# A change to a kernel

A Trainium2 kernel in raw Bass. Each change is traced through the code before it is run; then its result is given, and at the end why.

## The inputs

From the reference program:

~~~python
kernel_name = 'mk_rec_standalone_d1_rec_r8_1d18ba'
~~~

The reference program's inputs, by name, type and shape:

~~~text
r_X: int32 [2048, 39]
L0_rec_emb_table: float32 [39000, 64]
L0_rec_WQ: float32 [3, 64, 64]
L0_rec_WK: float32 [3, 64, 64]
L0_rec_WV: float32 [3, 64, 64]
L0_rec_WR: float32 [3, 64, 64]
L0_rec_W1: float32 [2496, 512]
L0_rec_b1: float32 [512]
L0_rec_W2: float32 [512, 256]
L0_rec_b2: float32 [256]
L0_rec_W3: float32 [256, 1]
L0_rec_b3: float32 [1]
L0_rec_Wlin: float32 [2496, 1]
~~~

## The kernel

This version passes the check below.

~~~python
from contextlib import ExitStack
import concourse.bass as bass
from concourse import mybir
F32 = mybir.dt.float32
F32R = mybir.dt.float32r
I32 = mybir.dt.int32
ALU = mybir.AluOpType
ACTF = mybir.ActivationFunctionType
AX = mybir.AxisListType
def autoint(nc, X, table, WQ, WK, WV, WR, W1, b1, W2, b2, W3, b3, Wlin, out):
    BATCH, F = X.shape
    VOCAB = table.shape[0] // F
    D = table.shape[1]
    L = WQ.shape[0]
    H = 2
    DH = D // H
    N1, N2 = W1.shape[1], W2.shape[1]
    TB = 128
    TILES = BATCH // TB
    NP = TB // 2
    UP = 4
    C = UP * F
    UL = NP // UP
    NU = L * UL
    SL = 4
    GROUPS = NU // SL
    XC = NP * F
    FC = (F + 1) // 2
    LASTW = (F - 2 * (FC - 1)) * D
    BK = 4
    NB = FC // BK
    HF = H * F
    KR = 64 + F
    W = 512
    KC = N1 // 128
    ctx = ExitStack()
    with ctx:
        def sb(name, shape, dt=F32):
            return ctx.enter_context(nc.sbuf_tensor(name, shape, dt))
        def bank(name):
            return ctx.enter_context(nc.psum_tensor(name, [128, W], F32))
        def sem(name):
            return ctx.enter_context(nc.semaphore(name))
        ident = sb("ident", [128, 128])
        ones = sb("ones", [128, 2, DH])
        ones_c = sb("ones_c", [128, 1])
        sel_f = sb("sel_f", [40, UP, KR])
        sel = sb("sel", [40, UP * KR], F32R)
        w_in = sb("w_in", [D, 2 * L, D])
        wT = sb("wT", [D, 2 * L, D])
        w_all = sb("w_all", [128, L, 4 * 128])
        w_grp = sb("w_grp", [128, GROUPS, 4 * 128])
        w_y = sb("w_y", [128, 2 * 128])
        w_r = sb("w_r", [128, 128])
        w1 = sb("w1", [128, FC, N1])
        w2 = sb("w2", [128, KC, N2])
        b1_b = sb("b1_b", [128, N1])
        b2_b = sb("b2_b", [128, N2])
        w3_b = sb("w3_b", [128, N2])
        b3_b = sb("b3_b", [128, 1])
        wl_in = sb("wl_in", [F, 2, D])
        wl = sb("wl", [128, F])
        idx_in = sb("idx_in", [128, TILES, F], I32)
        f_off = sb("f_off", [128, F], I32)
        idx = sb("idx", [128, TILES * F], I32)
        idx_t = sb("idx_t", [128, F], I32)
        emb = sb("emb", [128, F * D])
        embT = sb("embT", [128, FC, TB])
        xs = sb("xs", [128, (L + 1) * XC])
        x_bd = sb("x_bd", [128, 2, UP, KR])
        yv = sb("yv", [128, 2, UP, HF + D])
        v_sb = sb("v_sb", [128, SL, UP, D])
        s_sb = sb("s_sb", [KR, 2, UP, HF])
        p_sb = sb("p_sb", [KR, 2, UP, H, F])
        mx = sb("mx", [HF, 2 * UP])
        mhl = sb("mhl", [40, HF], F32R)
        rden = sb("rden", [128, C])
        att = sb("att", [128, C])
        pre = sb("pre", [128, SL, C])
        prod = sb("prod", [128, NP, F])
        red = sb("red", [128, TILES * NP])
        h1 = sb("h1", [128, N1])
        h1T = sb("h1T", [128, KC, 128])
        h2 = sb("h2", [128, N2])
        h2w = sb("h2w", [128, N2])
        dnn = sb("dnn", [128, TILES])
        att_o = sb("att_o", [128, TILES])
        dnn_o = sb("dnn_o", [128, TILES])
        tot = sb("tot", [128, TILES])
        y_out = sb("y_out", [TILES, 128])
        Yb, Tb, Ob, Hb = (bank(n) for n in ("Yb", "Tb", "Ob", "Hb"))
        SV = [ctx.enter_context(nc.psum_tensor(n, [128, 2 * W], F32)) for n in ("SV0", "SV1")]
        PW = HF + D
        TRB = [Tb, Yb, SV[0]]
        def sv_view(slot, rows, lo, hi):
            return SV[slot][rows, :].rearrange("q (b w) -> q b w", w=W)[:, :, 0:2 * PW].rearrange(
                "q b (p c) -> q b p c", c=PW)[:, :, :, lo:hi]
        def sv_at(slot, p, rows, lo, hi):
            at = (p // 2) * W + (p % 2) * PW
            return SV[slot][rows, at + lo:at + hi]
        ld_w = sem("ld_w")
        ld_i = sem("ld_i")
        ld_d = sem("ld_d")
        pre_pool = sem("pre_pool")
        pre_dve = sem("pre_dve")
        pre_pe = sem("pre_pe")
        weights_ready = sem("weights_ready")
        idx_ready = sem("idx_ready")
        gathered = sem("gathered")
        tr_ps = sem("tr_ps")
        embT_ready = sem("embT_ready")
        l1_ps = sem("l1_ps")
        h1_ready = sem("h1_ready")
        h1T_ps = sem("h1T_ps")
        h1T_ready = sem("h1T_ready")
        l2_ps = sem("l2_ps")
        x0_ready = sem("x0_ready")
        h_free = sem("h_free")
        lin_free = sem("lin_free")
        idx_copied = sem("idx_copied")
        red_done = sem("red_done")
        dchain = sem("dchain")
        pe_passed = sem("pe_passed")
        pool_passed = sem("pool_passed")
        x_copied = sem("x_copied")
        w_ready = sem("w_ready")
        y_ps = sem("y_ps")
        y_ready = sem("y_ready")
        s_ps = sem("s_ps")
        s_ready = sem("s_ready")
        t_ps = sem("t_ps")
        m_ready = sem("m_ready")
        mt_ps = sem("mt_ps")
        hi_ready = sem("hi_ready")
        mhl_ready = sem("mhl_ready")
        e_ps = sem("e_ps")
        p_ready = sem("p_ready")
        o_ps = sem("o_ps")
        rden_ready = sem("rden_ready")
        att_ready = sem("att_ready")
        pre_ready = sem("pre_ready")
        x_new = sem("x_new")
        fin_pe = sem("fin_pe")
        fin_dve = sem("fin_dve")
        fin_act = sem("fin_act")
        stored = sem("stored")
        LD_W = 16 * (2 + 2 * L + 2 * L + 2)
        LD_D = 16 * 7
        block = ctx.enter_context(nc.Block())
        def each_group(eng, tile, step, last):
            for s in range(SL):
                step(tile, 0, s, 0)
            with eng.Fori(1, GROUPS) as g:
                for s in range(SL):
                    step(tile, g, s, 1)
            for s in range(SL):
                step(tile, None, s, 2)
                last(s)
        def w_count(tile, g, k):
            return (tile * GROUPS + g) * 2 + k
        def has(part, s, k):
            return (part == 0 and s - k >= 0) or part == 1 or (part == 2 and s - k < 0)
        def count(tile, g, part, s, k):
            return tile * NU + (NU if part == 2 else g * SL) + s - k + 1
        @block.sync
        def _(sp):
            sp.dma_start(idx_in[:], X.rearrange("(t p) f -> p t f", p=TB)).then_inc(ld_i, 16)
            sp.dma_start(w_in[:, 0:L, :], WQ.rearrange("l d c -> d l c")).then_inc(ld_w, 16)
            sp.dma_start(w_in[:, L:2 * L, :], WK.rearrange("l d c -> d l c")).then_inc(ld_w, 16)
            sp.wait_ge(pre_pool, 1)
            for l in range(L):
                for e in range(2):
                    lo = 64 * e
                    sp.dma_start(w_all[lo:lo + D, l, 256 + lo:256 + lo + D], WR[l]).then_inc(ld_w, 16)
                    sp.dma_start(w_all[lo:lo + D, l, 384:384 + D], WV[l]).then_inc(ld_w, 16)
            for e in range(2):
                sp.dma_start(wl_in[:, e, :], Wlin.rearrange("(f d) o -> f (d o)", f=F)).then_inc(ld_w, 16)
            sp.dma_start(w1[:, 0:FC - 1, :],
                         W1[0:(FC - 1) * 128, :].rearrange("(c p) n -> p c n", p=128)).then_inc(ld_d, 16)
            sp.dma_start(w1[0:LASTW, FC - 1, :], W1[(FC - 1) * 128:, :]).then_inc(ld_d, 16)
            sp.dma_start(w2[:], W2.rearrange("(c p) n -> p c n", p=128)).then_inc(ld_d, 16)
            sp.dma_start(b1_b[:], b1[None, :].to_broadcast([128, N1])).then_inc(ld_d, 16)
            sp.dma_start(b2_b[:], b2[None, :].to_broadcast([128, N2])).then_inc(ld_d, 16)
            sp.dma_start(w3_b[:], W3.rearrange("n o -> o n").to_broadcast([128, N2])).then_inc(ld_d, 16)
            sp.dma_start(b3_b[:], b3[None, :].to_broadcast([128, 1])).then_inc(ld_d, 16)
            sp.wait_ge(fin_act, 1)
            sp.dma_start(out.rearrange("(t p) o -> t (p o)", p=128), y_out[:]).then_inc(stored, 16)
            sp.wait_ge(stored, 16)
        @block.gpsimd
        def _(pool):
            nc.gpsimd.memset(w_all[:], 0.0).then_inc(pre_pool, 1)
            nc.gpsimd.iota(f_off[:], pattern=[[VOCAB, F]], base=0, channel_multiplier=0).then_inc(pre_pool, 1)
            nc.gpsimd.memset(ident[:], 0.0).then_inc(pre_pool, 1)
            nc.gpsimd.memset(sel_f[:], 0.0).then_inc(pre_pool, 1)
            pool.wait_ge(pre_pool, 4)
            nc.gpsimd.affine_select(out=ident[:], in_=ident[:], compare_op=ALU.not_equal, fill=1.0, base=0,
                                    pattern=[[-1, 128]], channel_multiplier=1).then_inc(pre_pool, 1)
            for part, row0 in enumerate((0, 32)):
                for e in range(2):
                    cols = sel_f[:, :, 64 * e:64 * e + F]
                    done = nc.gpsimd.affine_select(out=cols, in_=cols, compare_op=ALU.not_equal, fill=-1.0, base=-row0 - e,
                                                   pattern=[[-2, UP], [0, F]], channel_multiplier=1)
                done.then_inc(pre_pool, 1)
                if part == 0:
                    pool.wait_ge(pre_pool, 6)
            def gather():
                for f in range(F):
                    nc.gpsimd.indirect_dma_start(
                        out=emb[:, f * D:(f + 1) * D], out_offset=None, in_=table,
                        in_offset=bass.IndirectOffsetOnAxis(ap=idx_t[:, f:f + 1], axis=0),
                    ).then_inc(gathered, 16)
            pool.wait_ge(idx_ready, 1)
            nc.gpsimd.tensor_copy(idx_t[:], idx[:, 0:F]).then_inc(idx_copied, 1)
            pool.wait_ge(idx_copied, 1)
            gather()
            def lin(tile):
                pool.wait_ge(x_new, tile * NU + NU)
                nc.gpsimd.tensor_tensor(prod[:], xs[:, L * XC:(L + 1) * XC].rearrange("p (n f) -> p n f", f=F),
                                        wl[:, None, :].to_broadcast([128, NP, F]), ALU.mult).then_inc(lin_free, 1)
            with pool.Fori(0, TILES - 1) as tile:
                pool.wait_ge(tr_ps, (tile + 1) * NB)
                nc.gpsimd.tensor_copy(idx_t[:], idx[:, bass.ds((tile + 1) * F, F)]).then_inc(idx_copied, 1)
                pool.wait_ge(idx_copied, tile + 2)
                pool.sem_inc(pool_passed, 1)
                gather()
                lin(tile)
            lin(TILES - 1)
        @block.tensor
        def _(pe):
            pe.wait_ge(pre_pool, 5)
            pe.wait_ge(ld_w, LD_W)
            for k in range(2 * L):
                nc.tensor.transpose(Yb[0:D, k * D:(k + 1) * D], w_in[:, k, :], ident[0:D, 0:D])
            nc.tensor.transpose(Tb[0:128, 0:F], wl_in[:].rearrange("f e d -> f (e d)"),
                                ident[0:F, 0:F]).then_inc(pre_pe, 1)
            pe.wait_ge(pre_dve, 1)
            for l in range(L):
                for h in range(H):
                    for e in range(2):
                        last = nc.tensor.matmul([SV[1], SV[0]][h][64 * e:64 * e + D, l * D:(l + 1) * D],
                                                wT[DH * h:DH * (h + 1), l, :],
                                                wT[DH * h:DH * (h + 1), L + l, :], start=True, stop=True)
            last.then_inc(pre_pe, 1)
            def embed(tile):
                pe.wait_ge(gathered, (tile + 1) * (16 * F))
                for k in range(NB):
                    if k >= 3:
                        pe.wait_ge(embT_ready, tile * NB + (k - 2))
                    for c in range(BK):
                        n = k * BK + c
                        w = LASTW if n == FC - 1 else 128
                        last = nc.tensor.transpose(TRB[k % 3][0:w, c * 128:(c + 1) * 128],
                                                   emb[:, n * 128:n * 128 + w], ident[:])
                    last.then_inc(tr_ps, 1)
                pe.wait_ge(h_free, tile + 1)
                pe.wait_ge(embT_ready, (tile + 1) * NB)
                for n in range(FC):
                    w = LASTW if n == FC - 1 else 128
                    last = nc.tensor.matmul(Hb[:], embT[0:w, n, :], w1[0:w, n, :], start=(n == 0), stop=(n == FC - 1))
                last.then_inc(l1_ps, 1)
            def step(tile, g, s, part):
                def cnt(k):
                    return count(tile, g, part, s, k)
                if has(part, s, 3):
                    pe.wait_ge(p_ready, cnt(3))
                    pe.sem_inc(pe_passed, 1)
                elif has(part, s, 1):
                    pe.wait_ge(y_ready, cnt(1))
                    pe.sem_inc(pe_passed, 1)
                if has(part, s, 2):
                    pe.wait_ge(m_ready, cnt(2))
                    nc.tensor.transpose(Hb[0:2 * UP, 0:HF], mx[:], ident[0:HF, 0:HF]).then_inc(mt_ps, 1)
                if has(part, s, 1):
                    pe.wait_ge(x_copied, cnt(1))
                    for p in range(UP):
                        last = nc.tensor.matmul(sv_at((s - 1) % 2, p, slice(0, KR), 0, PW),
                                                x_bd[:, (s - 1) % 2, p, :], yv[:, (s - 1) % 2, p, :],
                                                start=(p % 2 == 0), stop=(p % 2 == 1), skip_group_check=True)
                    last.then_inc(s_ps, 1)
                if has(part, s, 0):
                    if s == 0:
                        pe.wait_ge(w_ready, w_count(tile, g, 1))
                    for h in range(H):
                        last = nc.tensor.matmul(Yb[:, h * C:(h + 1) * C], w_y[:, h * 128:(h + 1) * 128],
                                                xs[:, bass.ds((g * SL + s) * C, C)], start=True, stop=True)
                    last.then_inc(y_ps, 1)
                if has(part, s, 2):
                    pe.wait_ge(mhl_ready, cnt(2))
                    for p in range(UP):
                        last = nc.tensor.matmul(sv_at(s % 2, p, slice(0, KR), 0, HF), sel[:, p * KR:(p + 1) * KR],
                                                mhl[:], start=False, stop=True, skip_group_check=True)
                    last.then_inc(e_ps, 1)
                if has(part, s, 1):
                    pe.wait_ge(s_ready, cnt(1))
                    for p in range(UP):
                        last = nc.tensor.transpose(Tb[0:HF, p * 128:p * 128 + KR], s_sb[:, (s - 1) % 2, p, :],
                                                   ident[0:KR, 0:KR])
                    last.then_inc(t_ps, 1)
                if has(part, s, 3):
                    if part == 1 or has(part, s, 4):
                        pe.wait_ge(pre_ready, cnt(4))
                    if part == 1 and s < 3:
                        at = (g * SL + (s - 3)) * C
                    else:
                        at = ((NU if part == 2 else g * SL) + s - 3) * C
                    if s == 3 and part < 2:
                        pe.wait_ge(w_ready, w_count(tile, g, 2))
                    nc.tensor.matmul(Ob[:, 2 * C:3 * C], w_r[:], xs[:, bass.ds(at, C)], start=True, stop=True)
                    for e in range(2):
                        for h in range(H):
                            po = 64 * e + DH * h
                            nc.tensor.matmul(Ob[po:po + DH, C:2 * C], ones[0:KR, e, :], p_sb[:, (s - 3) % 2, :, h, :],
                                             start=True, stop=True)
                    for p in range(UP):
                        for e in range(2):
                            for h in range(H):
                                lo, po = 64 * e, 64 * e + DH * h
                                last = nc.tensor.matmul(Ob[po:po + DH, p * F:(p + 1) * F],
                                                        v_sb[lo:lo + F, (s - 3) % SL, p, DH * h:DH * (h + 1)],
                                                        p_sb[lo:lo + F, (s - 3) % 2, p, h, :],
                                                        start=True, stop=True)
                    last.then_inc(o_ps, 1)
            def tile_body(tile):
                embed(tile)
                pe.wait_ge(x0_ready, tile + 1)
                pe.sem_inc(pe_passed, 1)
                def last(s):
                    if s == 0:
                        pe.wait_ge(h1_ready, tile + 1)
                        for k in range(KC):
                            t = nc.tensor.transpose(Yb[:, k * 128:(k + 1) * 128], h1[:, k * 128:(k + 1) * 128], ident[:])
                        t.then_inc(h1T_ps, 1)
                    if s == 1:
                        pe.wait_ge(h1T_ready, tile + 1)
                        for k in range(KC):
                            t = nc.tensor.matmul(Hb[:, 0:N2], h1T[:, k, :], w2[:, k, :], start=(k == 0), stop=(k == KC - 1))
                        t.then_inc(l2_ps, 1)
                each_group(pe, tile, step, last)
            pe.wait_ge(weights_ready, 1)
            pe.wait_ge(ld_d, LD_D)
            with pe.Fori(0, TILES) as tile:
                tile_body(tile)
            pe.wait_ge(red_done, TILES)
            for t in range(TILES):
                for e in range(2):
                    lo = 64 * e
                    last = nc.tensor.matmul(Yb[lo:lo + NP, t:t + 1], red[lo:lo + D, t * NP:(t + 1) * NP],
                                            ones_c[lo:lo + D, :], start=True, stop=True)
            last.then_inc(fin_pe, 1)
            pe.wait_ge(fin_dve, 2)
            nc.tensor.transpose(Tb[0:TILES, 0:128], tot[:], ident[:]).then_inc(fin_pe, 1)
        @block.scalar
        def _(act):
            def step(tile, g, s, part):
                def cnt(k):
                    return count(tile, g, part, s, k)
                if has(part, s, 1):
                    act.wait_ge(s_ps, cnt(1))
                    nc.scalar.copy(s_sb[:, (s - 1) % 2, :, :].rearrange("q (b p) c -> q b p c", p=2),
                                   sv_view((s - 1) % 2, slice(0, KR), 0, HF)).then_inc(s_ready, 1)
                    nc.scalar.copy(v_sb[0:KR, (s - 1) % SL, :, :].rearrange("q (b p) c -> q b p c", p=2),
                                   sv_view((s - 1) % 2, slice(0, KR), HF, PW))
                if has(part, s, 0):
                    act.wait_ge(y_ps, cnt(0))
                    nc.scalar.copy(yv[:, s % 2, :, 0:HF].rearrange("q p (h f) -> q h p f", h=H),
                                   Yb[:, 0:H * C].rearrange("q (h p f) -> q h p f", h=H, p=UP)).then_inc(y_ready, 1)
                if has(part, s, 2):
                    act.wait_ge(e_ps, cnt(2))
                    nc.scalar.activation(p_sb[:, s % 2, :, :, :].rearrange("q (b p) h f -> q b p (h f)", p=2),
                                         sv_view(s % 2, slice(0, KR), 0, HF), ACTF.Exp).then_inc(p_ready, 1)
                if has(part, s, 4):
                    act.wait_ge(pre_ready, cnt(4))
                    if part == 1:
                        at = (g * SL + (s - 4 + UL)) * C
                    else:
                        at = ((NU if part == 2 else 0) + s - 4 + UL) * C
                    nc.scalar.activation(xs[:, bass.ds(at, C)], pre[:, s, :], ACTF.Relu).then_inc(x_new, 1)
            with act.Fori(0, TILES) as tile:
                for k in range(NB):
                    act.wait_ge(tr_ps, tile * NB + (k + 1))
                    src = TRB[k % 3]
                    if k == NB - 1:
                        n = BK - 1
                        nc.scalar.copy(embT[:, k * BK:k * BK + n, :].rearrange("q c b -> q (c b)"), src[:, 0:n * 128])
                        nc.scalar.copy(embT[0:LASTW, k * BK + n, :], src[0:LASTW, n * 128:W]).then_inc(embT_ready, 1)
                    else:
                        nc.scalar.copy(embT[:, k * BK:(k + 1) * BK, :].rearrange("q c b -> q (c b)"),
                                       src[:, 0:W]).then_inc(embT_ready, 1)
                act.wait_ge(lin_free, tile + 1)
                def last(s):
                    if s == 0:
                        act.wait_ge(h1T_ps, tile + 1)
                        nc.scalar.activation(h1T[:].rearrange("q k b -> q (k b)"), Yb[:], ACTF.Relu).then_inc(h1T_ready, 1)
                each_group(act, tile, step, last)
            act.wait_ge(fin_pe, 2)
            nc.scalar.activation(y_out[:], Tb[0:TILES, 0:128], ACTF.Sigmoid).then_inc(fin_act, 1)
        @block.vector
        def _(dve):
            nc.vector.memset(x_bd[:], 0.0)
            nc.vector.memset(mhl[:].bitcast(F32), 0.0)
            nc.vector.memset(ones[:], 0.0).then_inc(h_free, 1)
            dve.wait_ge(h_free, 1)
            dve.wait_ge(ld_i, 16)
            dve.wait_ge(pre_pool, 7)
            nc.vector.tensor_tensor(idx[:].rearrange("q (t f) -> q t f", f=F), idx_in[:],
                                    f_off[:, None, :].to_broadcast([128, TILES, F]), ALU.add).then_inc(idx_ready, 1)
            nc.vector.memset(ones_c[:], 1.0)
            for e in range(2):
                nc.vector.memset(ones[64 * e:64 * e + 32, e, :], 1.0)
                nc.vector.memset(ones[64 * e + 32:64 * e + F, e, :], 1.0)
            nc.vector.tensor_copy(sel[:], sel_f[:].rearrange("q p j -> q (p j)")).then_inc(lin_free, 1)
            dve.wait_ge(pre_pe, 1)
            nc.vector.tensor_copy(wl[:], Tb[:, 0:F])
            nc.vector.tensor_copy(wT[:].rearrange("q k d -> q (k d)"), Yb[0:D, 0:2 * L * D]).then_inc(pre_dve, 1)
            dve.wait_ge(pre_pe, 2)
            for e in range(2):
                lo = 64 * e
                for h in range(H):
                    last = nc.vector.tensor_copy(
                        w_all[lo:lo + D, :, h * 128 + lo:h * 128 + lo + D],
                        [SV[1], SV[0]][h][lo:lo + D, 0:L * D].rearrange("q (l d) -> q l d", l=L))
            last.then_inc(dchain, 1)
            dve.wait_ge(dchain, 1)
            for l in range(L):
                n = GROUPS // L
                last = nc.vector.tensor_copy(w_grp[:, l * n:(l + 1) * n, :],
                                             w_all[:, l:l + 1, :].to_broadcast([128, n, 512]))
            last.then_inc(weights_ready, 1)
            dve.wait_ge(weights_ready, 1)
            dve.wait_ge(ld_d, LD_D)
            def step(tile, g, s, part):
                def cnt(k):
                    return count(tile, g, part, s, k)
                if has(part, s, 4):
                    dve.wait_ge(o_ps, cnt(4))
                if part < 2:
                    if s == 0:
                        nc.vector.tensor_copy(w_y[:], w_grp[:, bass.ds(g, 1), 0:256].rearrange(
                            "q g c -> q (g c)")).then_inc(w_ready, 1)
                    if s == 3:
                        nc.vector.tensor_copy(w_r[:], w_grp[:, bass.ds(g, 1), 256:384].rearrange(
                            "q g c -> q (g c)")).then_inc(w_ready, 1)
                if has(part, s, 2):
                    dve.wait_ge(mt_ps, cnt(2))
                    nc.vector.tensor_copy(mhl[0:2 * UP, :], Hb[0:2 * UP, 0:HF]).then_inc(hi_ready, 1)
                    dve.wait_ge(hi_ready, cnt(2))
                    nc.vector.tensor_tensor(mhl[32:32 + 2 * UP, :], Hb[0:2 * UP, 0:HF],
                                            mhl[0:2 * UP, :].bitcast(F32), ALU.subtract).then_inc(mhl_ready, 1)
                if part < 2:
                    if s < 2:
                        nc.vector.tensor_copy(yv[:, s, :, HF:HF + D],
                                              w_grp[:, bass.ds(g, 1), 384:384 + D].to_broadcast([128, UP, D]))
                    for e in range(2):
                        lo = 64 * e
                        done = nc.vector.tensor_copy(x_bd[lo:lo + D, s % 2, :, lo:lo + F],
                                                     xs[lo:lo + D, bass.ds((g * SL + s) * C, C)].rearrange("q (p f) -> q p f", p=UP))
                    done.then_inc(x_copied, 1)
                if has(part, s, 4):
                    nc.vector.reciprocal(rden[:], Ob[:, C:2 * C]).then_inc(rden_ready, 1)
                    dve.wait_ge(rden_ready, cnt(4))
                    nc.vector.tensor_tensor(att[:], Ob[:, 0:C], rden[:], ALU.mult).then_inc(att_ready, 1)
                    dve.wait_ge(att_ready, cnt(4))
                    nc.vector.tensor_tensor(pre[:, s, :], Ob[:, 2 * C:3 * C], att[:], ALU.add).then_inc(pre_ready, 1)
                if has(part, s, 1):
                    dve.wait_ge(t_ps, cnt(1))
                    nc.vector.tensor_reduce(mx[:], Tb[0:HF, :].rearrange("q (n j) -> q n j", j=64)[:, :, 0:F],
                                            AX.X, ALU.max).then_inc(m_ready, 1)
            with dve.Fori(0, TILES) as tile:
                for k in range(NB):
                    dve.wait_ge(embT_ready, tile * NB + (k + 1))
                    for e in range(2):
                        for odd in range(2):
                            n = BK - 1 if odd and k == NB - 1 else BK
                            src = embT[64 * odd:64 * odd + D, k * BK:k * BK + n, NP * e:NP * (e + 1)]
                            dst = xs[64 * e:64 * e + D, 0:XC].rearrange("q (p f) -> q f p", f=F)
                            f0 = 2 * BK * k + odd
                            last = nc.vector.tensor_copy(dst[:, f0:f0 + 2 * (n - 1) + 1:2, :], src)
                last.then_inc(x0_ready, 1)
                dve.wait_ge(x0_ready, tile + 1)
                dve.wait_ge(l1_ps, tile + 1)
                nc.vector.tensor_tensor(h1[:], Hb[:], b1_b[:], ALU.add).then_inc(h1_ready, 1)
                def last_steps(s):
                    if s == 1:
                        dve.wait_ge(l2_ps, tile + 1)
                        nc.vector.tensor_tensor(h2[:], Hb[:, 0:N2], b2_b[:], ALU.add).then_inc(h_free, 1)
                        dve.wait_ge(h_free, tile + 2)
                        nc.vector.scalar_tensor_tensor(out=h2w[:], in0=h2[:], scalar=0.0, in1=w3_b[:],
                                                       op0=ALU.max, op1=ALU.mult).then_inc(dchain, 1)
                        dve.wait_ge(dchain, tile * 2 + 2)
                        nc.vector.tensor_reduce(dnn[:, bass.ds(tile, 1)], h2w[:], AX.X, ALU.add).then_inc(dchain, 1)
                each_group(dve, tile, step, last_steps)
                dve.wait_ge(lin_free, tile + 2)
                nc.vector.tensor_reduce(red[:, bass.ds(tile * NP, NP)], prod[:], AX.X, ALU.add).then_inc(red_done, 1)
            dve.wait_ge(fin_pe, 1)
            nc.vector.tensor_scalar(att_o[:], Yb[:, 0:TILES], 0.0, None, ALU.max)
            nc.vector.tensor_scalar(dnn_o[:], dnn[:], b3_b[:, 0:1], 0.0, ALU.add, ALU.max).then_inc(fin_dve, 1)
            dve.wait_ge(fin_dve, 1)
            nc.vector.tensor_tensor(tot[:], att_o[:], dnn_o[:], ALU.add).then_inc(fin_dve, 1)
_INS = ["r_X", "L0_rec_emb_table", "L0_rec_WQ", "L0_rec_WK", "L0_rec_WV", "L0_rec_WR", "L0_rec_W1", "L0_rec_b1",
        "L0_rec_W2", "L0_rec_b2", "L0_rec_W3", "L0_rec_b3", "L0_rec_Wlin"]
def kernel(**inputs):
    import numpy as np
    import concourse.bacc as bacc
    from concourse.bass_utils import run_bass_kernel_spmd
    nc = bacc.Bacc("TRN2", target_bir_lowering=False, num_devices=1)
    arrays, args = {}, []
    for name in _INS:
        a = np.ascontiguousarray(inputs[name])
        arrays[name] = a
        args.append(nc.dram_tensor(name, a.shape, mybir.dt.from_np(a.dtype), kind="ExternalInput").ap())
    out = nc.dram_tensor("y", (inputs["r_X"].shape[0], 1), F32, kind="ExternalOutput").ap()
    autoint(nc, *args, out)
    r = run_bass_kernel_spmd(nc, [arrays], core_ids=[0])
    return r.results[0]["y"]
~~~

## The check

Each version is built for the chip and then run in the instruction-level simulator with its race detector on. The run must end, and the outputs must be finite and agree with the reference within bounds. A version can fail by a data race, a semaphore race, a deadlock, NaN or inf, wrong values, a read of memory that it has not written, or a refusal by the build. The simulator fills memory that was never written with NaN and refuses most reads of bytes that still belong to an earlier tile. The race detector takes semaphore waits and drains, with what follows from them, as order. Queue order serves between TensorE's matmuls and transposes, except in the row-tile case below; on another engine it does not order a compute instruction's write after an earlier compute instruction's read, whatever the distance. It also counts as data races, when nothing orders them, two engines on one PSUM bank and 32-partition quadrant, reads included; two matmuls from different row tiles of one tiling mode into one bank and quadrant; and two Pool instructions in which different Q7 cores both read or both write the same 16 partitions, the cores being counted from each operand's start partition. A wait on an engine's compute instruction covers its earlier compute instructions. Most reads of SBUF or PSUM bytes last written under another tensor's name are refused, padding included.

## Change 1, to the kernel above

~~~diff
--- before.py
+++ after.py
@@ -134,6 +134,7 @@
         hi_ready = sem("hi_ready")
         mhl_ready = sem("mhl_ready")
         e_ps = sem("e_ps")
+        den_ps = sem("den_ps")
         p_ready = sem("p_ready")
         o_ps = sem("o_ps")
         rden_ready = sem("rden_ready")
@@ -242,6 +243,7 @@
                                                 wT[DH * h:DH * (h + 1), L + l, :], start=True, stop=True)
             last.then_inc(pre_pe, 1)
             def embed(tile):
+                pe.wait_ge(h_free, tile + 1)
                 pe.wait_ge(gathered, (tile + 1) * (16 * F))
                 for k in range(NB):
                     if k >= 3:
@@ -252,7 +254,6 @@
                         last = nc.tensor.transpose(TRB[k % 3][0:w, c * 128:(c + 1) * 128],
                                                    emb[:, n * 128:n * 128 + w], ident[:])
                     last.then_inc(tr_ps, 1)
-                pe.wait_ge(h_free, tile + 1)
                 pe.wait_ge(embT_ready, (tile + 1) * NB)
                 for n in range(FC):
                     w = LASTW if n == FC - 1 else 128
@@ -269,7 +270,7 @@
                     pe.sem_inc(pe_passed, 1)
                 if has(part, s, 2):
                     pe.wait_ge(m_ready, cnt(2))
-                    nc.tensor.transpose(Hb[0:2 * UP, 0:HF], mx[:], ident[0:HF, 0:HF]).then_inc(mt_ps, 1)
+                    nc.tensor.transpose(Yb[0:2 * UP, 2 * C:2 * C + HF], mx[:], ident[0:HF, 0:HF]).then_inc(mt_ps, 1)
                 if has(part, s, 1):
                     pe.wait_ge(x_copied, cnt(1))
                     for p in range(UP):
@@ -277,6 +278,9 @@
                                                 x_bd[:, (s - 1) % 2, p, :], yv[:, (s - 1) % 2, p, :],
                                                 start=(p % 2 == 0), stop=(p % 2 == 1), skip_group_check=True)
                     last.then_inc(s_ps, 1)
+                if has(part, s, 2):
+                    pe.wait_ge(mhl_ready, cnt(2))
+                    pe.sem_inc(pe_passed, 1)
                 if has(part, s, 0):
                     if s == 0:
                         pe.wait_ge(w_ready, w_count(tile, g, 1))
@@ -285,7 +289,6 @@
                                                 xs[:, bass.ds((g * SL + s) * C, C)], start=True, stop=True)
                     last.then_inc(y_ps, 1)
                 if has(part, s, 2):
-                    pe.wait_ge(mhl_ready, cnt(2))
                     for p in range(UP):
                         last = nc.tensor.matmul(sv_at(s % 2, p, slice(0, KR), 0, HF), sel[:, p * KR:(p + 1) * KR],
                                                 mhl[:], start=False, stop=True, skip_group_check=True)
@@ -305,12 +308,13 @@
                         at = ((NU if part == 2 else g * SL) + s - 3) * C
                     if s == 3 and part < 2:
                         pe.wait_ge(w_ready, w_count(tile, g, 2))
-                    nc.tensor.matmul(Ob[:, 2 * C:3 * C], w_r[:], xs[:, bass.ds(at, C)], start=True, stop=True)
                     for e in range(2):
                         for h in range(H):
                             po = 64 * e + DH * h
-                            nc.tensor.matmul(Ob[po:po + DH, C:2 * C], ones[0:KR, e, :], p_sb[:, (s - 3) % 2, :, h, :],
-                                             start=True, stop=True)
+                            last = nc.tensor.matmul(Hb[po:po + DH, 0:C], ones[0:KR, e, :], p_sb[:, (s - 3) % 2, :, h, :],
+                                                    start=True, stop=True)
+                    last.then_inc(den_ps, 1)
+                    nc.tensor.matmul(Ob[:, C:2 * C], w_r[:], xs[:, bass.ds(at, C)], start=True, stop=True)
                     for p in range(UP):
                         for e in range(2):
                             for h in range(H):
@@ -325,15 +329,15 @@
                 pe.wait_ge(x0_ready, tile + 1)
                 pe.sem_inc(pe_passed, 1)
                 def last(s):
-                    if s == 0:
+                    if s == 1:
                         pe.wait_ge(h1_ready, tile + 1)
                         for k in range(KC):
                             t = nc.tensor.transpose(Yb[:, k * 128:(k + 1) * 128], h1[:, k * 128:(k + 1) * 128], ident[:])
                         t.then_inc(h1T_ps, 1)
-                    if s == 1:
+                    if s == 2:
                         pe.wait_ge(h1T_ready, tile + 1)
                         for k in range(KC):
-                            t = nc.tensor.matmul(Hb[:, 0:N2], h1T[:, k, :], w2[:, k, :], start=(k == 0), stop=(k == KC - 1))
+                            t = nc.tensor.matmul(Tb[:, 0:N2], h1T[:, k, :], w2[:, k, :], start=(k == 0), stop=(k == KC - 1))
                         t.then_inc(l2_ps, 1)
                 each_group(pe, tile, step, last)
             pe.wait_ge(weights_ready, 1)
@@ -388,7 +392,7 @@
                                        src[:, 0:W]).then_inc(embT_ready, 1)
                 act.wait_ge(lin_free, tile + 1)
                 def last(s):
-                    if s == 0:
+                    if s == 1:
                         act.wait_ge(h1T_ps, tile + 1)
                         nc.scalar.activation(h1T[:].rearrange("q k b -> q (k b)"), Yb[:], ACTF.Relu).then_inc(h1T_ready, 1)
                 each_group(act, tile, step, last)
@@ -433,38 +437,41 @@
                     return count(tile, g, part, s, k)
                 if has(part, s, 4):
                     dve.wait_ge(o_ps, cnt(4))
+                if has(part, s, 2):
+                    dve.wait_ge(mt_ps, cnt(2))
+                    nc.vector.tensor_copy(mhl[0:2 * UP, :], Yb[0:2 * UP, 2 * C:2 * C + HF]).then_inc(hi_ready, 1)
+                    dve.wait_ge(hi_ready, cnt(2))
+                    nc.vector.tensor_tensor(mhl[32:32 + 2 * UP, :], Yb[0:2 * UP, 2 * C:2 * C + HF],
+                                            mhl[0:2 * UP, :].bitcast(F32), ALU.subtract).then_inc(mhl_ready, 1)
+                if part < 2 and s == 0:
+                    nc.vector.tensor_copy(w_y[:], w_grp[:, bass.ds(g, 1), 0:256].rearrange(
+                        "q g c -> q (g c)")).then_inc(w_ready, 1)
+                if has(part, s, 4):
+                    dve.wait_ge(rden_ready, cnt(4))
+                    nc.vector.tensor_tensor(att[:], Ob[:, 0:C], rden[:], ALU.mult).then_inc(att_ready, 1)
                 if part < 2:
-                    if s == 0:
-                        nc.vector.tensor_copy(w_y[:], w_grp[:, bass.ds(g, 1), 0:256].rearrange(
-                            "q g c -> q (g c)")).then_inc(w_ready, 1)
                     if s == 3:
                         nc.vector.tensor_copy(w_r[:], w_grp[:, bass.ds(g, 1), 256:384].rearrange(
                             "q g c -> q (g c)")).then_inc(w_ready, 1)
-                if has(part, s, 2):
-                    dve.wait_ge(mt_ps, cnt(2))
-                    nc.vector.tensor_copy(mhl[0:2 * UP, :], Hb[0:2 * UP, 0:HF]).then_inc(hi_ready, 1)
-                    dve.wait_ge(hi_ready, cnt(2))
-                    nc.vector.tensor_tensor(mhl[32:32 + 2 * UP, :], Hb[0:2 * UP, 0:HF],
-                                            mhl[0:2 * UP, :].bitcast(F32), ALU.subtract).then_inc(mhl_ready, 1)
-                if part < 2:
                     if s < 2:
                         nc.vector.tensor_copy(yv[:, s, :, HF:HF + D],
                                               w_grp[:, bass.ds(g, 1), 384:384 + D].to_broadcast([128, UP, D]))
+                if has(part, s, 4):
+                    dve.wait_ge(att_ready, cnt(4))
+                    nc.vector.tensor_tensor(pre[:, s, :], Ob[:, C:2 * C], att[:], ALU.add).then_inc(pre_ready, 1)
+                if part < 2:
                     for e in range(2):
                         lo = 64 * e
                         done = nc.vector.tensor_copy(x_bd[lo:lo + D, s % 2, :, lo:lo + F],
                                                      xs[lo:lo + D, bass.ds((g * SL + s) * C, C)].rearrange("q (p f) -> q p f", p=UP))
                     done.then_inc(x_copied, 1)
-                if has(part, s, 4):
-                    nc.vector.reciprocal(rden[:], Ob[:, C:2 * C]).then_inc(rden_ready, 1)
-                    dve.wait_ge(rden_ready, cnt(4))
-                    nc.vector.tensor_tensor(att[:], Ob[:, 0:C], rden[:], ALU.mult).then_inc(att_ready, 1)
-                    dve.wait_ge(att_ready, cnt(4))
-                    nc.vector.tensor_tensor(pre[:, s, :], Ob[:, 2 * C:3 * C], att[:], ALU.add).then_inc(pre_ready, 1)
                 if has(part, s, 1):
                     dve.wait_ge(t_ps, cnt(1))
                     nc.vector.tensor_reduce(mx[:], Tb[0:HF, :].rearrange("q (n j) -> q n j", j=64)[:, :, 0:F],
                                             AX.X, ALU.max).then_inc(m_ready, 1)
+                if has(part, s, 3):
+                    dve.wait_ge(den_ps, cnt(3))
+                    nc.vector.reciprocal(rden[:], Hb[:, 0:C]).then_inc(rden_ready, 1)
             with dve.Fori(0, TILES) as tile:
                 for k in range(NB):
                     dve.wait_ge(embT_ready, tile * NB + (k + 1))
@@ -480,9 +487,9 @@
                 dve.wait_ge(l1_ps, tile + 1)
                 nc.vector.tensor_tensor(h1[:], Hb[:], b1_b[:], ALU.add).then_inc(h1_ready, 1)
                 def last_steps(s):
-                    if s == 1:
+                    if s == 2:
                         dve.wait_ge(l2_ps, tile + 1)
-                        nc.vector.tensor_tensor(h2[:], Hb[:, 0:N2], b2_b[:], ALU.add).then_inc(h_free, 1)
+                        nc.vector.tensor_tensor(h2[:], Tb[:, 0:N2], b2_b[:], ALU.add).then_inc(h_free, 1)
                         dve.wait_ge(h_free, tile + 2)
                         nc.vector.scalar_tensor_tensor(out=h2w[:], in0=h2[:], scalar=0.0, in1=w3_b[:],
                                                        op0=ALU.max, op1=ALU.mult).then_inc(dchain, 1)
~~~

### Trace

1. The diff, in order.
- Semaphore `den_ps` is added.
- `embed` waits for `h_free` before its transposes instead of before the layer-1 matmuls.
- The `mx` transpose goes to `Yb[0:2*UP, 2*C:2*C+HF]` instead of `Hb`.
- The `mhl_ready` wait moves ahead of the y matmuls, with one more `pe_passed` increment.
- The denominator matmuls go to `Hb[.., 0:C]` with `den_ps`, and the residual goes to `Ob[:, C:2*C]`.
- The h1 transposes move to last(1) on PE and ACT. Layer 2 moves to last(2) and from `Hb` to `Tb`.
- In the DVE step, the mhl pair comes first, then the `w_y` copy, `att`, `w_r`, yv, `pre`, x_bd and the `mx` reduce. The reciprocal of unit s-3 comes last.
- `h2` reads `Tb` in last_steps(2).

2. Shapes. `Yb` gets 8F columns of y plus 2F of mx, 10F in all. The passing `Ob` held 12F within 512 columns, so 10F fits and does not overlap `[0:8F]`. `Hb[:, 0:4F]` and `Ob[:, 0:8F]` fit too. The subtract has one PSUM and one SBUF input, both starting at partition 0, which is legal for VectorE.

3. `Yb` now has three users: PE, ACT (yv copy) and DVE (mhl). Can the mx transpose meet ACT's yv copy? At part 0, s=2, PE first waits `y_ready, cnt(1)` = 2, so the copy of unit 1 has landed. At s=3 it waits `p_ready, cnt(3)` = 1. ACT issues that exp in its step 2 after the yv copy of unit 2, so the wait covers the copy. In part 1, g=1, s=0, `p_ready` is 2, from ACT's step 3, after that step's yv copy. Part 2, s=0 is the same. The transpose therefore never overlaps ACT.

4. Can the y matmuls or ACT meet DVE's two reads of `Yb`? PE executes `pe.wait_ge(mhl_ready, cnt(2))` before the y matmuls, and `mhl_ready` is on the subtract, the later reader. ACT's yv copy reads `Yb` only after `y_ps`, which follows. At part 0, s=0 and s=1, no mx value exists; s=0 is behind `embT_ready` and s=1 behind `y_ready`. This bank is ordered.

5. The h1 transposes fill all of `Yb` in last(1). The mx transpose last runs in part 2, s=1 (1-2<0), and its `mhl_ready` wait is in that same step. Step 2 has no mx transpose. ACT reads `Yb` in its own last(1), and PE waits `h1T_ready` in last(2). The next tile's embed at k=1 comes after both.

6. `Hb` denominators. Step s writes unit s-3 and DVE reads it at the end of its step s. Could step s+1 overwrite it too soon? PE waits `pre_ready, cnt(4)` first, the `pre` of that same unit, which DVE issues after the reciprocal and behind a `rden_ready` wait on it. At part 0, s=3 there is no such wait. There, earlier `x_copied` waits cover the h1 add's read of `Hb`. The previous tile's last reciprocal (part 2, s=2) precedes the h2 add that raises `h_free`, so embed's wait covers it. Question closed.

7. Row tiles. The denominator matmuls contract over KR rows from partition 0 and the h loop gives distinct column ranges. No row tile at 64 writes `Hb`. In `Ob`, the residual and then the value matmuls keep the order and output quadrants they had, and each uses start=True on single-shot outputs, so clearing has_written bits destroys no open sum.

8. `rden` is carried across steps. Unit 0 is inverted at part 0, s=3, where `den_ps, cnt(3)` = 1. At part 1, g=1, s=0, `rden_ready, cnt(4)` = 4-4+1 = 1, the same unit. Then `den_ps` = 2 is awaited. In part 2, reciprocals run at s=0..2 and att at s=0..3, so counts stay at NU per tile. Write after read on one engine: the reciprocal follows `dve.wait_ge(att_ready, cnt(4))`, which covers att's read of `rden`.

9. `att` is rewritten one step after `pre` reads it. The `o_ps, cnt(4)` wait comes from a PE step that had waited `pre_ready` for the preceding unit. Across tiles, DVE's own `x0_ready` wait covers the older instructions. `pre[:, s]` was read by ACT four steps earlier, and `o_ps` carries `p_ready`, which covers that relu.

10. Moved DVE writes. `mhl` is written after `mt_ps, cnt(2)`, and PE's previous e matmuls precede that transpose; PE's earlier `mhl_ready` wait orders the subtract's own read. `mx` is rewritten after the same `mt_ps`. yv slot s and x_bd slot s%2 were last read by the s matmuls of PE step s-1, again before this `mt_ps`. `w_y` at s=0 follows `o_ps` from PE step s=3 of the previous group, issued after its y matmul. `w_r` at s=3 waits `o_ps` = g*SL, so the old group's units are all done.

11. Is there a cycle in the waits? PE step s needs `m_ready` and `x_copied` from DVE step s-1, then issues mt. DVE gives mhl, then `w_y`; PE waits them in that order. DVE's att and pre need only `o_ps` from PE step s-1. PE then passes `pre_ready` and `w_ready`, and issues `den_ps`, which DVE awaits last, after `t_ps`, issued earlier by PE. ACT's exp needs `e_ps`, which needs only mhl and w_y. In last(1), `h1T_ps` needs `h1_ready`, already raised; `l2_ps` follows `h1T_ready`. The early `h_free` = tile+1 comes from the previous tile, or from the initial memset. None forms a cycle.

12. `Tb` for layer 2: its last attention content is reduced in DVE's part 2, s=0, and PE waits that `m_ready` at s=1. The h2 read of `Tb` must precede the next tile's k=0 transpose; the moved `h_free` wait supplies exactly this. SV0 at k=2 was last read by an exp whose `p_ready` PE has waited by part 2, s=2.

13. Each semaphore still has one incrementing engine in the loop, and `pe_passed` has no waiter. Arithmetic is unchanged: `pre` reads the residual at `C:2*C`, where it is now written. The riskiest new access is the shared `Yb` bank, closed by the `mhl_ready` wait ahead of the y matmuls. The forecast is a pass.

Verdict before the run: it passes the check (chance of passing: 91 in 100).

### Result

The version passed the check.

## Why change 1 passed

A near version failed with a data race:

~~~text
PsumBankConflict: PSUM bank conflict (core 0): Activation READ(Yb) and the earlier PE WRITE(Yb) both use PSUM bank 0, partitions 0-31, and nothing orders them: the earlier instruction is PE instruction #1745 and engine Activation is only synchronized with PE instructions through #1744.
Prior Instruction I-881 :  PE Matmult wait:S[m_ready]>=R[PE_tmp_831] out=[dt.float32@Yb_set+312:[[512, 8], [1, 78]]] in=[dt.float32@ident_set:[[128, 78], [1, 78]], dt.float32@mx_set:[[8, 78], [1, 8]]] start_tensor_calc=True stop_tensor_calc=True is_transpose=True tile_size=(128, 32) tile_position=(0, 0)  update:S[mt_ps]++1
[cut]
~~~

From that version to this one:

~~~diff
--- before.py
+++ after.py
@@ -330,10 +330,10 @@
                 pe.sem_inc(pe_passed, 1)
                 def last(s):
-                    if s == 0:
+                    if s == 1:
                         pe.wait_ge(h1_ready, tile + 1)
                         for k in range(KC):
                             t = nc.tensor.transpose(Yb[:, k * 128:(k + 1) * 128], h1[:, k * 128:(k + 1) * 128], ident[:])
                         t.then_inc(h1T_ps, 1)
-                    if s == 1:
+                    if s == 2:
                         pe.wait_ge(h1T_ready, tile + 1)
                         for k in range(KC):
@@ -393,5 +393,5 @@
                 act.wait_ge(lin_free, tile + 1)
                 def last(s):
-                    if s == 0:
+                    if s == 1:
                         act.wait_ge(h1T_ps, tile + 1)
                         nc.scalar.activation(h1T[:].rearrange("q k b -> q (k b)"), Yb[:], ACTF.Relu).then_inc(h1T_ready, 1)
@@ -488,5 +488,5 @@
                 nc.vector.tensor_tensor(h1[:], Hb[:], b1_b[:], ALU.add).then_inc(h1_ready, 1)
                 def last_steps(s):
-                    if s == 1:
+                    if s == 2:
                         dve.wait_ge(l2_ps, tile + 1)
                         nc.vector.tensor_tensor(h2[:], Tb[:, 0:N2], b2_b[:], ALU.add).then_inc(h_free, 1)
~~~

The place most easily broken is bank `Yb`, now shared by y, the `mx` transpose and the h1 transposes.

In the near version, `last(0)` filled `Yb` and raised `h1T_ps`. ACT then read all of `Yb` in its relu. PE went straight on to part 2, s=1, where `has(part, s, 2)` holds (1-2<0), and issued the `mx` transpose into `Yb`. PE waited for `h1T_ready` only in `last(1)`, after that step.

The message names this transpose as I-881: out at `Yb_set+312`, which is 2C with F=39, waiting on `m_ready`. ACT was synchronized only through #1744, likely the last h1 transpose. ACT READ is likely the h1T relu.

Here the branch is `if s == 1:`. The last `mx` transpose precedes it, and PE's `mhl_ready` wait in step 1 covers DVE's reads. Part 2, s=2 has 2-2<0 false, so nothing writes `Yb` before `pe.wait_ge(h1T_ready, tile + 1)` in `last(2)`.

The rule, from the check and message: two engines on one PSUM bank and quadrant need order, whatever the columns. The Trainium skill's PSUM page reports the same hazard on the chip. The passing kernel before the change put the `mx` transpose in `Hb`, so its `last(0)` was safe.

The trace in hindsight. The forecast was right. Step 5 decided it: last `mx` transpose at part 2, s=1, none at s=2, and `h1T_ready` awaited in `last(2)`.

Step 7's "distinct column ranges" holds only for column tiles of the array. In `Hb` every denominator goes to columns `0:C`, and `e` and `h` choose the partitions `po:po + DH`.

Step 11 is false three times. "PE step s needs `m_ready` and `x_copied` from DVE step s-1, then issues mt": PE issues the `mx` transpose right after the `m_ready` wait, and waits for `x_copied` only afterwards. "DVE's att and pre need only `o_ps` from PE step s-1": in queue order they also follow that step's `mt_ps` wait, and att waits `rden_ready`. "`e_ps`, which needs only mhl and w_y": PE also passes the `p_ready` (cnt(3)), `m_ready` and `x_copied` waits before those matmuls. None of these makes a cycle, since `mt_ps` is raised before PE waits for `pre_ready`.

The pass settles for the simulator the reuse of `Hb` and `Tb` and the carried `rden`.

To carry over. When a PSUM bank gains another user, find each engine's read of the whole bank at the loop tail and check that the next writer's queue already contains a wait on that read. Disjoint columns do not help.
